# Weight-chunk streaming on the sync queue: static unrolling, a semaphore per chunk, and no limit on loads in flight

A Trainium2 kernel in raw Bass, reviewed for correctness before it was run.

## The reference

~~~python
import numpy as np
import jax
import jax.numpy as jnp
def _softmax(x, axis=-1):
    return jax.nn.softmax(x, axis=axis)
def _gelu(x):
    return jax.nn.gelu(x, approximate=True)
def _silu(x):
    return jax.nn.silu(x)
def _sigmoid(x):
    return jax.nn.sigmoid(x)
def _layernorm(x, axis=-1, eps=1e-05):
    m = jnp.mean(x, axis=axis, keepdims=True)
    v = jnp.var(x, axis=axis, keepdims=True)
    return (x - m) / jnp.sqrt(v + eps)
def _scatter_add(tgt, idx, src, axis=0):
    return tgt.at[idx].add(src)
def _segment_sum(src, seg, n):
    return jax.ops.segment_sum(src, seg, n)
kernel_name = 'mk_adaln_ffn_d1_seqx_r4_291817'
def setup_inputs(seed: int=0):
    np.random.seed(seed)
    _w = jnp.asarray
    def _rec_inputs():
        import jax
        import jax.numpy as jnp
        _rk = jax.random.key(seed)
        x = 7.22e-05 + 1 * jax.random.normal(jax.random.fold_in(_rk, 1), (2, 1024, 256), jnp.float32)
        _lenS = 1024 - jax.random.randint(jax.random.fold_in(_rk, 7), (2,), 0, max(1, 1024 // 4) + 1, jnp.int32)
        _lenS2 = 1024 - jax.random.randint(jax.random.fold_in(_rk, 8), (2,), 0, max(1, 1024 // 4) + 1, jnp.int32)
        cond_8 = jax.random.uniform(jax.random.fold_in(_rk, 11), (2, 8), jnp.float32, 0.0, 0.999837)
        return (x, cond_8)
    x, cond_8 = _rec_inputs()
    def _L0_cond_setup():
        import jax, jax.numpy as jnp
        import numpy as np
        key = jax.random.key(seed)
        k1, k2, k3, k4, k5 = jax.random.split(key, 5)
        B, N, T, O, G = (32, 64, 256, 256, 8)
        x = jax.random.normal(k1, (B, N, T), dtype=jnp.float32)
        y = jax.random.uniform(k2, (B, G), dtype=jnp.float32)
        weight = jax.random.normal(k3, (G, O, T), dtype=jnp.float32) * (1.0 / np.sqrt(T))
        mask = jax.random.uniform(k4, (O, T), dtype=jnp.float32)
        bias = jax.random.normal(k5, (O,), dtype=jnp.float32)
        return {'x': x, 'y': y, 'weight': weight, 'mask': mask, 'bias': bias}
    _L0_cond_all = _L0_cond_setup()
    _L0_cond_in = {k: v for k, v in _L0_cond_all.items() if k in ('weight', 'mask', 'bias')}
    del _L0_cond_all
    def _L0_ffn_setup():
        import jax, jax.numpy as jnp
        import numpy as np
        B, S, D, H, E = (4, 512, 256, 1024, 8)
        key = jax.random.key(seed)
        ks = jax.random.split(key, 8)
        s_d = 1.0 / np.sqrt(D)
        s_h = 1.0 / np.sqrt(H)
        return {'x': jax.random.normal(ks[0], (B, S, D), dtype=jnp.float32), 'gate_w': jax.random.uniform(ks[1], (E, D), jnp.float32, -s_d, s_d), 'gate_b': jax.random.uniform(ks[2], (E,), jnp.float32, -s_d, s_d), 'w1': jax.random.uniform(ks[3], (E, H, D), jnp.float32, -s_d, s_d), 'b1': jax.random.uniform(ks[4], (E, H), jnp.float32, -s_d, s_d), 'w2': jax.random.uniform(ks[5], (E, D, H), jnp.float32, -s_h, s_h), 'b2': jax.random.uniform(ks[6], (E, D), jnp.float32, -s_h, s_h)}
    _L0_ffn_all = _L0_ffn_setup()
    _L0_ffn_in = {k: v for k, v in _L0_ffn_all.items() if k in ('gate_w', 'gate_b', 'w1', 'b1', 'w2', 'b2')}
    del _L0_ffn_all
    return {'x': x, 'cond_8': cond_8, 'L0_cond_weight': _L0_cond_in['weight'], 'L0_cond_mask': _L0_cond_in['mask'], 'L0_cond_bias': _L0_cond_in['bias'], 'L0_ffn_gate_w': _L0_ffn_in['gate_w'], 'L0_ffn_gate_b': _L0_ffn_in['gate_b'], 'L0_ffn_w1': _L0_ffn_in['w1'], 'L0_ffn_b1': _L0_ffn_in['b1'], 'L0_ffn_w2': _L0_ffn_in['w2'], 'L0_ffn_b2': _L0_ffn_in['b2']}
def reference(x, cond_8, L0_cond_weight, L0_cond_mask, L0_cond_bias, L0_ffn_gate_w, L0_ffn_gate_b, L0_ffn_w1, L0_ffn_b1, L0_ffn_w2, L0_ffn_b2):
    import jax
    import jax.numpy as jnp
    def _L0_cond_ref(x, y, weight, mask, bias):
        import jax, jax.numpy as jnp
        import numpy as np
        masked_w = weight * mask[None, :, :]
        w_bot = jnp.einsum('bg,got->bot', y, masked_w)
        return jnp.einsum('bnt,bot->bno', x, w_bot) + bias
    def _L0_ffn_ref(x, gate_w, gate_b, w1, b1, w2, b2):
        import jax, jax.numpy as jnp
        import numpy as np
        B, S, D, H, E = (4, 512, 256, 1024, 8)
        b, s, d = x.shape
        xf = x.reshape(-1, d)
        logits = xf @ gate_w.T + gate_b
        top1 = jnp.argmax(logits, axis=-1)
        out = jnp.zeros_like(xf)
        n_experts = w1.shape[0]
        for e in range(n_experts):
            h = jax.nn.relu(xf @ w1[e].T + b1[e])
            y = h @ w2[e].T + b2[e]
            out = out + jnp.where((top1 == e)[:, None], y, jnp.zeros((), y.dtype))
        return out.reshape(b, s, d)
    x = x + _L0_ffn_ref(_L0_cond_ref(x, cond_8, L0_cond_weight, L0_cond_mask, L0_cond_bias), L0_ffn_gate_w, L0_ffn_gate_b, L0_ffn_w1, L0_ffn_b1, L0_ffn_w2, L0_ffn_b2)
    return x
_drawn_inputs = setup_inputs
def setup_inputs(seed=0):
    import zlib
    import numpy as np
    out = dict(_drawn_inputs(seed))
    spreads = {}
    factors = {'L0_ffn_b1': 4.216, 'L0_ffn_b2': 3.278}
    for name, (base, spread) in spreads.items():
        noise = np.random.default_rng([zlib.crc32(name.encode()), seed]).standard_normal(out[name].shape)
        drawn = base * np.exp(spread * noise) if base else spread * noise
        out[name] = jnp.asarray(drawn.astype(out[name].dtype))
    for name, factor in factors.items():
        out[name] = (out[name] * factor).astype(out[name].dtype)
    return out
~~~

## The kernel before

This version passed the check below.

~~~python
from contextlib import ExitStack
import concourse.bass as bass
from concourse import mybir
ALU = mybir.AluOpType
ACT = mybir.ActivationFunctionType
AX = mybir.AxisListType
F32 = mybir.dt.float32
F16 = mybir.dt.float16
BF16 = mybir.dt.bfloat16
I32 = mybir.dt.int32
P = 128
B, S, D = 2, 1024, 256
E, H, G = 8, 1024, 8
TOK = B * S
TT = TOK // P
TPB = S // P
KD = D // P
KH = H // P
SLOT_TILES = TOK // P + E - 1
ST = SLOT_TILES + 1
NT = SLOT_TILES + 3
CW = KD * D
CH = 1024
CPL = D * H // P // CH
CPE = 2 * CPL
CHUNKS = E * CPE
AHEAD = 4
LOADED = 2 * CPE
EARLY = 4
PER_TILE = 2
WSCALE = 64.0
RING = 6
HALF = KH * P // 2
SURE = TOK // P
LOOPS = (SURE - 2) // RING
AFTER = 2 + LOOPS * RING
STORES = ((0, 6), (6, 10), (10, 13), (13, 15), (15, 16))
assert EARLY == AHEAD
X16_PLACE = CHUNKS - LOADED
IN_FLIGHT = 3
WARM = 8
EP = 32
CG = P // EP
FIRST_STORES = 2
XC = S // CG
def build(nc, x_t, x_rows, cond_y, cond_w, cond_mask, cond_bias, gate_t, gate_b, w_all, b1, b2, out):
    both_rows = nc.dram_tensor("both_rows", [TOK, 2 * D], F32, kind="Internal").ap()
    with ExitStack() as ctx:
        def sb(name, shape, dt=F32):
            return ctx.enter_context(nc.sbuf_tensor(name, shape, dt))
        def sem(name):
            return ctx.enter_context(nc.semaphore(name))
        wsp = sb("wsp", [P, (CHUNKS + AHEAD) * 2 * CH], F16)
        def place32(n):
            return wsp[:, bass.ds(n * 2 * CH, 2 * CH)].bitcast(F32)
        def hi_of(n):
            return wsp[:, bass.ds(n * 2 * CH, CH)]
        def lo_of(n):
            return wsp[:, bass.ds(n * 2 * CH + CH, CH)]
        at = (CHUNKS + AHEAD - 2 * CPE) * 2 * CH
        condw = wsp[:, at:at + CPE * 2 * CH].bitcast(F32).rearrange("p (g n) -> p g n", g=G)
        at += CPE * 2 * CH
        xT = wsp[:, at:at + CPE * 2 * CH].bitcast(F32).rearrange("p (k n) -> p k n", k=KD)
        x16 = wsp[:, X16_PLACE * 2 * CH:(X16_PLACE + 4) * 2 * CH].rearrange("p (a k n) -> p a k n", a=2, k=KD)
        stage = sb("stage", [P, TT * D + 5 * CW])
        xf = stage[:, 0:TT * D].rearrange("p (t n) -> p t n", n=D)
        at = TT * D
        wbot = stage[:, at:at + 2 * CW].rearrange("p (b k n) -> p b k n", b=B, k=KD)
        oh_slot = stage[:, at:at + TT * P // 2].bitcast(F16).rearrange("p (t n) -> p t n", t=TT)
        at += 2 * CW
        w_t = stage[:, at:at + 2 * CW].bitcast(F16).rearrange("p (b a n) -> p b a n", b=B, a=2)
        at += 2 * CW
        mask = stage[:, at:at + CW]
        w1s = stage[:, 0:2 * CPL * CH].bitcast(F16).rearrange("p (b n) -> p b n", b=2)
        hT = sb("hT", [P, 2, 2, KH * P], F16)
        tables = hT[:, :, :, :].rearrange("p b a n -> p (b a n)").bitcast(F32)
        y_diag = tables[:, 0:G * P].rearrange("p (g n) -> p g n", g=G)
        taken = [0]
        def table(words):
            taken[0] += words
            assert taken[0] <= 2 * KH * P
            return tables[:, taken[0] - words:taken[0]]
        logits_t = table(B * XC)
        pick = table(TT * E).rearrange("p (t e) -> p t e", e=E)
        per_tile = table(E * TT)
        upto = table(E * TT).rearrange("p (e t) -> p e t", e=E)
        place = table(E * TT).rearrange("p (e t) -> p e t", e=E)
        sel = table(TT * ST).rearrange("p (t n) -> p t n", n=ST)
        tok_rhs = table(TT * ST // 2).bitcast(F16).rearrange("p (t n) -> p t n", n=ST)
        past = table(NT * E).rearrange("p (t e) -> p t e", e=E)
        b2_all = sb("b2_all", [P, E, D])
        y_all = sb("y_all", [P, B * G])
        gate = sb("gate", [P, KD, CG * EP])
        bias_col = sb("bias_col", [P, KD])
        gate_w = sb("gate_w", [P, B, KD * EP])
        logit_bias = sb("logit_bias", [P, 1])
        gate_bias = sb("gate_bias", [P, 1])
        b1_col = sb("b1_col", [P, E * KH])
        ident = sb("ident", [P, P])
        ones = sb("ones", [P, E * TT])
        before = sb("before", [P, P], BF16)
        ones_h = sb("ones_h", [P, P], BF16)
        iota_r = sb("iota_r", [P, P], F16)
        e_less_8 = sb("e_less_8", [P, E])
        tile_no = sb("tile_no", [P, ST])
        tile_at = sb("tile_at", [P, NT])
        usual_goal = sb("usual_goal", [P, NT])
        tok_no = sb("tok_no", [P, TT])
        best = sb("best", [P, TT])
        first = sb("first", [P, TT])
        oh = sb("oh", [P, E, TT], BF16)
        count = sb("count", [P, E])
        padded_i = sb("padded_i", [P, 2, E], I32)
        padded = sb("padded", [P, E])
        ends = sb("ends", [P, E])
        offs = sb("offs", [P, 3, E])
        slot_f = sb("slot_f", [P, TT])
        slot_i = sb("slot_i", [P, 3, TT], I32)
        slot_lo = sb("slot_lo", [P, TT])
        slot_hi = sb("slot_hi", [P, TT])
        warm = sb("warm", [P, 1])
        tok_of_slot = sb("tok_of_slot", [P, ST], I32)
        tile_e = sb("tile_e", [P, NT])
        goal_f = sb("goal_f", [P, 2, NT])
        same = sb("same", [P, NT])
        packed = sb("packed", [P, 4, ST])
        tile_expert = sb("tile_expert", [P, ST], I32)
        tile_plan = sb("tile_plan", [P, ST], I32)
        tiles_used = sb("tiles_used", [P, 2], I32)
        rows_in = sb("rows_in", [P, RING, 2 * D])
        xg, res = rows_in[:, :, 0:D], rows_in[:, :, D:2 * D]
        xs = sb("xs", [P, 2, 2, D], F16)
        psum = ctx.enter_context(nc.psum_tensor("psum", [P, 8, 512], F32))
        ps_prefix = psum[:, 0, 0:E * TT]
        ps_xT = [psum[:, 7 * n, 0:D] for n in range(2)]
        ps_wT = [psum[:, 1, :], psum[:, 2, :]]
        ps_gate = [psum[:, 3, 0:KD * EP], psum[:, 0, 0:KD * EP]]
        ps_gate_bias = psum[:, 7, 0:1]
        ps_logits_t = [psum[:, 5 + b, 0:XC] for b in range(B)]
        ps_logits = psum[:, 3, 0:TT * EP]
        ps_wbot1 = psum[:, 4, :]
        ps_count, ps_tok = psum[:, 0, E * TT:2 * E * TT], psum[:, 0, 2 * E * TT:2 * E * TT + ST]
        ps_rows = [psum[:, 4 + n, 0:D] for n in range(4)]
        ps_h = [[psum[:, 1 + 2 * n + q, :] for q in range(2)] for n in range(2)]
        ps_y = [psum[:, 5 + n, 0:D] for n in range(2)]
        ld_y, ld_mask, ld_small, ld_b1, ld_b2 = map(sem, ["ld_y", "ld_mask", "ld_small", "ld_b1", "ld_b2"])
        ld_cw = [sem(f"ld_cw{n}") for n in range(4)]
        ld_x = [sem(f"ld_x{n}") for n in range(B)]
        ld_chunk = [sem(f"ld_chunk{n}") for n in range(CPE)]
        landed = sem("landed")
        consts = sem("consts")
        pool_step = sem("pool_step")
        y_diag_ready = sem("y_diag_ready")
        wbot1_ps = sem("wbot1_ps")
        wbot0_ready = sem("wbot0_ready")
        wbot1_ready = sem("wbot1_ready")
        wT_ps = sem("wT_ps")
        wT_ready = sem("wT_ready")
        wT_lo_ready = sem("wT_lo_ready")
        x16_hi_ready = sem("x16_hi_ready")
        x16_lo_ready = [sem(f"x16_lo_ready{n}") for n in range(4)]
        primed = sem("primed")
        y_seeded = sem("y_seeded")
        h_seeded = sem("h_seeded")
        gate_ps = sem("gate_ps")
        gate_w_ready = sem("gate_w_ready")
        gate_bias_ps = sem("gate_bias_ps")
        logit_bias_ready = sem("logit_bias_ready")
        logits_t_ps = sem("logits_t_ps")
        logits_t_ready = sem("logits_t_ready")
        logits_ps = sem("logits_ps")
        rows_ps = sem("rows_ps")
        rows_ready = sem("rows_ready")
        rows_stored = [sem(f"rows_stored{n}") for n in range(len(STORES))]
        hi_ready = sem("hi_ready")
        lo_late = sem("lo_late")
        oh_ready = sem("oh_ready")
        rank_ps = sem("rank_ps")
        dve_step = sem("dve_step")
        tok_rhs_ready = sem("tok_rhs_ready")
        tok_ps = sem("tok_ps")
        experts_known = sem("experts_known")
        routed = sem("routed")
        x_in = [sem(f"x_in{n}") for n in range(RING)]
        x_stored = sem("x_stored")
        stored = [sem(f"stored{n}") for n in range(RING)]
        xT_ps = sem("xT_ps")
        xhi_ready = sem("xhi_ready")
        xlo_ready = sem("xlo_ready")
        w1_ready = sem("w1_ready")
        h_ps = sem("h_ps")
        hhi_ready = sem("hhi_ready")
        hlo_ready = sem("hlo_ready")
        y_ps = sem("y_ps")
        y_ready = sem("y_ready")
        N_CONST = 10
        RANKS_AFTER = 3
        HIGH_AFTER = (2, 6, 10)
        def quarter(q):
            return slice(q * TOK // 4, (q + 1) * TOK // 4)
        def late(i, n):
            return not isinstance(i, int) or i >= n
        class Plan:
            def __init__(self, eng, i):
                word = eng.value_load(tile_plan[0:1, bass.ds(i + 1, 1)], min_val=0, max_val=(1 << 18) - 1)
                self.expert, self.next_expert = word & 7, (word >> 3) & 7
                self.goal, self.next_goal = (word >> 6) & 31, (word >> 11) & 31
                self.same, self.next_same = (word >> 16) & 1, (word >> 17) & 1
        def following_plan(eng, i, plan):
            return None if isinstance(i, int) and i == SLOT_TILES - 1 else Plan(eng, i + 1)
        def split_chunks(eng, split, done, goal):
            more = goal - done
            with eng.If(more > 0):
                with eng.Fori(0, more) as m:
                    split(nc.s_assert_within(done + m, 0, CHUNKS - EARLY - 1, skip_runtime_bounds_check_because=
                                             "done + m < goal, which is at most CHUNKS - EARLY"))
            with eng.Else():
                eng.nop()
        def if_used(eng, used, i, work):
            if not isinstance(i, int) or i < SURE:
                work()
            elif i < SLOT_TILES:
                with eng.If(used > i):
                    work()
                with eng.Else():
                    eng.nop()
        def load_used(eng):
            return eng.value_load(tiles_used[0:1, 1:2], min_val=SURE, max_val=SLOT_TILES)
        def slot_tiles(eng, tile, plans=True):
            plan = tile(0, 0, 0, 1, plans and Plan(eng, 0))
            tile(1, 1, 1, 1, plan)
            with eng.Fori(0, LOOPS) as j:
                plan = plans and Plan(eng, RING * j + 2)
                for u in range(RING):
                    plan = tile(RING * j + 2 + u, u % 2, (2 + u) % RING, j + 1 + (2 + u) // RING, plan)
            plan = plans and Plan(eng, AFTER)
            for i in range(AFTER, SLOT_TILES):
                plan = tile(i, i % 2, i % RING, i // RING + 1, plan)
        block = ctx.enter_context(nc.Block())
        @block.sync
        def _(sp):
            sp.dma_start(y_all[:, :], cond_y.partition_broadcast(P)).then_inc(ld_y, 16)
            for n in range(4):
                sp.dma_start(condw[:, 2 * n:2 * n + 2, :], cond_w[n]).then_inc(ld_cw[n], 16)
            sp.dma_start(mask, cond_mask).then_inc(ld_mask, 16)
            for b in range(B):
                sp.dma_start(xT[:, :, b * S:(b + 1) * S], x_t[:, :, b * S:(b + 1) * S]).then_inc(ld_x[b], 16)
            def load_chunk(e, q):
                src = w_all[bass.ds(e, 1), :, q * CH:(q + 1) * CH].rearrange("o p n -> (o p) n")
                sp.dma_start(place32(e * CPE + q + AHEAD), src).then_inc(ld_chunk[q], 16)
            def confirm(q, turn):
                sp.wait_ge(ld_chunk[q], 16 * turn)
                sp.sem_inc(landed, 1)
            def store_rows(n):
                t, end = STORES[n]
                sp.wait_ge(rows_ready, end)
                sp.dma_start(both_rows[t * P:end * P, 0:D].rearrange("(t p) d -> p t d", p=P),
                             xf[:, t:end, :]).then_inc(rows_stored[n], 16)
            for q in range(CPE):
                load_chunk(0, q)
            for e in range(1, LOADED // CPE):
                for q in range(CPE):
                    confirm(q, e)
                    load_chunk(e, q)
            for n in range(len(STORES)):
                store_rows(n)
            for q in range(CPE):
                confirm(q, LOADED // CPE)
            sp.wait_ge(x_in[0], 16)
            sp.wait_ge(wbot0_ready, 1)
            sp.wait_ge(wbot1_ready, 1)
            sp.wait_ge(rows_ps, TT)
            for n in range(len(STORES)):
                sp.wait_ge(rows_stored[n], 16)
            for q in range(IN_FLIGHT):
                load_chunk(LOADED // CPE, q)
            sp.dma_start(b2_all[:, :, :], b2.partition_broadcast(P)).then_inc(ld_b2, 16)
            with sp.Fori(LOADED // CPE, E - 1) as e:
                for q in range(CPE):
                    confirm(q, e + 1)
                    load_chunk(e + (q + IN_FLIGHT) // CPE, (q + IN_FLIGHT) % CPE)
            for q in range(CPE):
                confirm(q, E)
                if q + IN_FLIGHT < CPE:
                    load_chunk(E - 1, q + IN_FLIGHT)
        @block.gpsimd
        def _(pool):
            g = nc.gpsimd
            g.memset(ident[:, :], 0.0).then_inc(pool_step, 1)
            g.memset(ones_h[:, :], 1.0).then_inc(pool_step, 1)
            pool.wait_ge(pool_step, 2)
            g.affine_select(out=ident[:, :], in_=ident[:, :], compare_op=ALU.not_equal, fill=1.0, base=0,
                            pattern=[[-1, P]], channel_multiplier=1).then_inc(consts, 1)
            g.memset(ones[:, :], 1.0).then_inc(consts, 1)
            g.affine_select(out=before[:, :], in_=ones_h[:, :], compare_op=ALU.is_gt, fill=0.0, base=0,
                            pattern=[[1, P]], channel_multiplier=-1).then_inc(consts, 1)
            def iota(t, pattern, base=0, cm=0):
                g.iota(t, pattern, base=base, channel_multiplier=cm,
                       allow_small_or_imprecise_dtypes=True).then_inc(consts, 1)
            iota(iota_r[:, :], [[1, P]])
            iota(e_less_8[:, :], [[1, E]], base=-E)
            iota(tile_no[:, :], [[1, ST]])
            iota(tile_at[:, :], [[P, NT]], base=-P)
            iota(tok_no[:, :], [[P, TT]], base=-TOK, cm=1)
            iota(usual_goal[:, :], [[PER_TILE, NT]], base=-2 * PER_TILE)
            g.memset(same[:, :], 0.0).then_inc(consts, 1)
            g.memset(rows_in[:, :, :], 0.0).then_inc(pool_step, 1)
            def token(i):
                return bass.IndirectOffsetOnAxis(ap=tok_of_slot[:, i:i + 1], axis=0)
            def gather(i):
                if i >= RING:
                    pool.wait_ge(stored[i % RING], 16 * (i // RING))
                g.indirect_dma_start(rows_in[:, i % RING, :], None, both_rows, token(i),
                                     bounds_check=TOK - 1, oob_is_err=False).then_inc(x_in[i % RING], 16)
            def scatter(i):
                pool.wait_ge(y_ready, i + 1)
                g.indirect_dma_start(out, token(i), res[:, i % RING, :], None,
                                     bounds_check=TOK - 1, oob_is_err=False).then_inc(stored[i % RING], 16)
            pool.wait_ge(pool_step, 3)
            for n in range(len(STORES)):
                pool.wait_ge(rows_stored[n], 16)
            pool.wait_ge(routed, 1)
            pool.wait_ge(x_stored, 32)
            for i in range(RING):
                gather(i)
            pool.wait_ge(experts_known, 1)
            used = load_used(pool)
            for i in range(SLOT_TILES):
                if_used(pool, used, i, lambda: scatter(i))
                if i >= 1:
                    if_used(pool, used, i + RING - 1, lambda: gather(i + RING - 1))
            for i in range(SURE - RING, SLOT_TILES):
                if_used(pool, used, i, lambda: pool.wait_ge(stored[i % RING], 16 * (i // RING + 1)))
        @block.scalar
        def _(act):
            a = nc.scalar
            act.dma_start(gate[:, :, :], gate_t).then_inc(ld_small, 16)
            act.dma_start(bias_col[:, :], cond_bias.rearrange("(k p) -> p k", p=P),
                          allow_slow_non_contiguous=True).then_inc(ld_small, 16)
            act.dma_start(b1_col[:, :], b1).then_inc(ld_b1, 16)
            act.dma_start(gate_bias[:, :], gate_b).then_inc(ld_small, 16)
            act.wait_ge(consts, 1)
            a.copy(warm[:, :], ident[:, 0:1])
            act.wait_ge(ld_y, 16)
            for n in range(G):
                a.mul(y_diag[:, n, :], ident[:, :], y_all[:, G + n:G + n + 1]).then_inc(y_diag_ready, 1)
            def x_high(q):
                act.wait_ge(ld_x[q // 2], 16)
                part = quarter(q)
                a.copy(x16[:, 0, :, part], xT[:, :, part]).then_inc(x16_hi_ready, 1)
            def w_t_out(b):
                act.wait_ge(wT_ps, b + 1)
                a.mul(w_t[:, b, 0, :], ps_wT[b], WSCALE).then_inc(wT_ready, 1)
            def high(n):
                act.wait_ge(landed, n + 1)
                a.mul(hi_of(n), place32(n + AHEAD), WSCALE).then_inc(hi_ready, 1)
            act.wait_ge(ld_small, 48)
            act.wait_ge(gate_bias_ps, 1)
            a.activation(logit_bias[:, :], ps_gate_bias, ACT.Identity, bias=gate_bias[:, 0:1]).then_inc(logit_bias_ready, 1)
            def x_store(h):
                part = slice(h * TOK // 2, (h + 1) * TOK // 2)
                act.dma_start(both_rows[part, D:2 * D].rearrange("(t p) d -> p t d", p=P),
                              x_rows[part, :].rearrange("(t p) d -> p t d", p=P)).then_inc(x_stored, 16)
            for q in range(4):
                x_high(q)
            x_store(0)
            high(0)
            w_t_out(0)
            w_t_out(1)
            x_store(1)
            for t in range(TT):
                act.wait_ge(rows_ps, t + 1)
                a.mul(xf[:, t, :], ps_rows[t % 4], 1.0 / WSCALE).then_inc(rows_ready, 1)
                if t in HIGH_AFTER:
                    high(1 + HIGH_AFTER.index(t))
            def high_late(m):
                act.wait_ge(landed, m + EARLY + 1)
                act.wait_ge(lo_late, m + 1)
                a.mul(hi_of(m + EARLY), place32(m + EARLY + AHEAD), WSCALE).then_inc(hi_ready, 1)
            act.wait_ge(experts_known, 1)
            def x_hi(i, b):
                act.wait_ge(xT_ps, i + 1)
                if late(i, 2):
                    act.wait_ge(h_ps, 2 * i - 2)
                for k in range(KD):
                    last = a.activation(xs[:, b, 0, k * P:(k + 1) * P], ps_xT[b][:, k * P:(k + 1) * P], ACT.Identity,
                                        bias=bias_col[:, k:k + 1])
                last.then_inc(xhi_ready, 1)
            def seed_h(i, b, e):
                if late(i, 2):
                    act.wait_ge(hlo_ready, 2 * i - 2)
                a.mul(psum[:, 1 + 2 * b:3 + 2 * b, :].rearrange("p q (c n) -> p (q c) n", n=P),
                      b1_col[:, bass.ds(e * KH, KH)].unsqueeze(2).to_broadcast([P, KH, P]), WSCALE).then_inc(h_seeded, 1)
            def seed_y(i, b, e):
                if late(i, 2):
                    act.wait_ge(y_ready, i - 1)
                a.mul(ps_y[b], b2_all[:, bass.ds(e, 1), :].rearrange("p a n -> p (a n)"),
                      WSCALE * WSCALE).then_inc(y_seeded, 1)
            def h_hi(i, b):
                if late(i, 2):
                    act.wait_ge(y_ps, i - 1)
                for q in range(2):
                    act.wait_ge(h_ps, 2 * i + q + 1)
                    a.activation(hT[:, b, 0, q * HALF:(q + 1) * HALF], ps_h[b][q], ACT.Relu).then_inc(hhi_ready, 1)
            used = load_used(act)
            plan = Plan(act, -1)
            act.wait_ge(ld_b1, 16)
            act.wait_ge(primed, 1)
            x_hi(0, 0)
            seed_h(0, 0, plan.next_expert)
            split_chunks(act, high_late, 0, plan.goal)
            split_chunks(act, high_late, plan.goal, plan.next_goal)
            def tile(i, b, r, turn, plan):
                if_used(act, used, i + 1, lambda: x_hi(i + 1, 1 - b))
                if_used(act, used, i + 2, lambda: split_chunks(act, high_late, plan.goal, plan.next_goal))
                next_plan = following_plan(act, i, plan)
                if_used(act, used, i + 1, lambda: seed_h(i + 1, 1 - b, plan.next_expert))
                if_used(act, used, i, lambda: h_hi(i, b))
                if not late(i, 1):
                    act.wait_ge(ld_b2, 16)
                if_used(act, used, i, lambda: seed_y(i, b, plan.expert))
                return next_plan
            slot_tiles(act, tile)
        @block.vector
        def _(dve):
            v = nc.vector
            step = [0]
            def then(ins):
                ins.then_inc(dve_step, 1)
                step[0] += 1
                dve.wait_ge(dve_step, step[0])
            dve.wait_ge(ld_y, 16)
            acc = wbot[:, 0, :, :].rearrange("p k n -> p (k n)")
            for n in range(G):
                if n % 2 == 0:
                    dve.wait_ge(ld_cw[n // 2], 16)
                if n == 0:
                    then(v.tensor_scalar(acc, condw[:, 0, :], y_all[:, 0:1], None, ALU.mult))
                else:
                    then(v.scalar_tensor_tensor(acc, condw[:, n, :], y_all[:, n:n + 1], acc, ALU.mult, ALU.add))
            dve.wait_ge(ld_mask, 16)
            v.tensor_tensor(acc, acc, mask, ALU.mult).then_inc(wbot0_ready, 1)
            dve.wait_ge(wbot1_ps, 1)
            v.tensor_tensor(wbot[:, 1, :, :].rearrange("p k n -> p (k n)"), ps_wbot1, mask, ALU.mult).then_inc(wbot1_ready, 1)
            def logits_t_out(b):
                dve.wait_ge(logits_t_ps, b + 1)
                v.tensor_scalar(logits_t[:, b * XC:(b + 1) * XC], ps_logits_t[b], logit_bias[:, 0:1], None,
                                ALU.add).then_inc(logits_t_ready, 1)
            def x_low(q):
                dve.wait_ge(x16_hi_ready, q + 1)
                part = quarter(q)
                v.tensor_tensor(x16[:, 1, :, part], xT[:, :, part], x16[:, 0, :, part],
                                ALU.subtract).then_inc(x16_lo_ready[q], 1)
            def w_t_low(b):
                dve.wait_ge(wT_ready, b + 1)
                v.scalar_tensor_tensor(w_t[:, b, 1, :], ps_wT[b], WSCALE, w_t[:, b, 0, :],
                                       ALU.mult, ALU.subtract).then_inc(wT_lo_ready, 1)
            def gate_w_out(b):
                dve.wait_ge(gate_ps, b + 1)
                v.tensor_copy(gate_w[:, b, :], ps_gate[b]).then_inc(gate_w_ready, 1)
            gate_w_out(0)
            gate_w_out(1)
            x_low(0)
            x_low(1)
            dve.wait_ge(logit_bias_ready, 1)
            logits_t_out(0)
            x_low(2)
            logits_t_out(1)
            x_low(3)
            w_t_low(0)
            def low(n):
                dve.wait_ge(hi_ready, n + 1)
                v.scalar_tensor_tensor(lo_of(n), place32(n + AHEAD), WSCALE, hi_of(n),
                                       ALU.mult, ALU.subtract).then_inc(lo_late, 1)
            def low_late(m):
                dve.wait_ge(hi_ready, m + EARLY + 1)
                v.scalar_tensor_tensor(lo_of(m + EARLY), place32(m + EARLY + AHEAD), WSCALE, hi_of(m + EARLY),
                                       ALU.mult, ALU.subtract).then_inc(lo_late, 1)
            def over_e(t):
                return t.unsqueeze(2).to_broadcast([P, TT, E])
            e_bc = e_less_8[:, :].unsqueeze(1).to_broadcast([P, TT, E])
            dve.wait_ge(logits_ps, 1)
            logits = ps_logits.rearrange("p (t e) -> p t e", e=EP)[:, :, 0:E]
            dve.wait_ge(consts, N_CONST)
            then(v.tensor_reduce(best[:, :], logits, AX.X, ALU.max))
            then(v.tensor_tensor(pick[:, :, :], logits, over_e(best[:, :]), ALU.is_equal))
            then(v.tensor_tensor(pick[:, :, :], pick[:, :, :], e_bc, ALU.mult))
            then(v.tensor_reduce(first[:, :], pick[:, :, :], AX.X, ALU.min))
            v.tensor_tensor(oh[:, :, :].rearrange("p e t -> p t e"), e_bc, over_e(first[:, :]),
                            ALU.is_equal).then_inc(oh_ready, 1)
            w_t_low(1)
            dve.wait_ge(rank_ps, 1)
            then(v.tensor_copy(per_tile[:, :], ps_count))
            v.tensor_reduce(count[:, :], per_tile[:, :].rearrange("p (e t) -> p e t", e=E), AX.X, ALU.add)
            upto_f = upto[:, :, :].rearrange("p e t -> p (e t)")
            then(v.tensor_tensor_scan(upto_f, ones[:, 0:E * TT], per_tile[:, :], 0.0, ALU.mult, ALU.add))
            then(v.tensor_scalar(padded_i[:, 0, :], count[:, :], float(P - 1), None, ALU.add))
            then(v.tensor_scalar(padded_i[:, 1, :], padded_i[:, 0, :], -P, None, ALU.bitwise_and))
            then(v.tensor_copy(padded[:, :], padded_i[:, 1, :]))
            v.tensor_tensor(offs[:, 1, :], upto[:, :, TT - 1], count[:, :], ALU.subtract)
            then(v.tensor_tensor_scan(ends[:, :], ones[:, 0:E], padded[:, :], 0.0, ALU.mult, ALU.add))
            then(v.tensor_tensor(offs[:, 0, :], ends[:, :], padded[:, :], ALU.subtract))
            then(v.tensor_tensor(offs[:, 2, :], offs[:, 0, :], offs[:, 1, :], ALU.subtract))
            place_f = place[:, :, :].rearrange("p e t -> p (e t)")
            then(v.tensor_tensor(place_f, upto_f, per_tile[:, :], ALU.subtract))
            then(v.tensor_tensor(place_f, ps_prefix, place_f, ALU.add))
            then(v.tensor_tensor(place[:, :, :], place[:, :, :], offs[:, 2, :].unsqueeze(2).to_broadcast([P, E, TT]), ALU.add))
            then(v.tensor_tensor(place[:, :, :], place[:, :, :], oh[:, :, :], ALU.mult))
            then(v.tensor_reduce(slot_f[:, :], place[:, :, :].rearrange("p e t -> p t e"), AX.X, ALU.add))
            then(v.tensor_copy(slot_i[:, 0, :], slot_f[:, :]))
            v.tensor_scalar(slot_i[:, 1, :], slot_i[:, 0, :], P - 1, None, ALU.bitwise_and)
            then(v.tensor_scalar(slot_i[:, 2, :], slot_i[:, 0, :], 7, None, ALU.logical_shift_right))
            v.tensor_copy(slot_lo[:, :], slot_i[:, 1, :])
            then(v.tensor_copy(slot_hi[:, :], slot_i[:, 2, :]))
            then(v.tensor_tensor(sel[:, :, :], tile_no[:, :].unsqueeze(1).to_broadcast([P, TT, ST]),
                                 slot_hi[:, :].unsqueeze(2).to_broadcast([P, TT, ST]), ALU.is_equal))
            v.tensor_tensor(tok_rhs[:, :, :], sel[:, :, :], tok_no[:, :].unsqueeze(2).to_broadcast([P, TT, ST]),
                            ALU.mult).then_inc(tok_rhs_ready, 1)
            for t in range(TT):
                v.tensor_scalar(oh_slot[:, t, :], iota_r[:, :], slot_lo[:, t:t + 1], None, ALU.is_equal).then_inc(tok_rhs_ready, 1)
            low(0)
            low(1)
            dve.wait_ge(tok_ps, 1)
            v.tensor_scalar(tok_of_slot[:, :], ps_tok, float(TOK), None, ALU.add).then_inc(routed, 1)
            then(v.tensor_tensor(past[:, :, :], ends[:, :].unsqueeze(1).to_broadcast([P, NT, E]),
                                 tile_at[:, :].unsqueeze(2).to_broadcast([P, NT, E]), ALU.is_le))
            then(v.tensor_reduce(tile_e[:, :], past[:, :, :], AX.X, ALU.add))
            then(v.tensor_scalar(tile_e[:, :], tile_e[:, :], float(E - 1), None, ALU.min))
            v.tensor_copy(tile_expert[:, :], tile_e[:, 1:1 + ST])
            then(v.tensor_scalar(goal_f[:, 0, :], tile_e[:, :], float(CPE), float(CPE - EARLY), ALU.mult, ALU.add))
            then(v.tensor_tensor(goal_f[:, 0, :], goal_f[:, 0, :], usual_goal[:, :], ALU.max))
            then(v.tensor_scalar(goal_f[:, 1, :], goal_f[:, 0, :], float(CHUNKS - EARLY), 0.0, ALU.min, ALU.max))
            v.tensor_tensor(same[:, 2:NT], tile_e[:, 2:NT], tile_e[:, 0:NT - 2], ALU.is_equal)
            then(v.tensor_scalar(tiles_used[:, 0:1], ends[:, E - 1:E], 1.0, None, ALU.mult))
            v.tensor_scalar(tiles_used[:, 1:2], tiles_used[:, 0:1], 7, None, ALU.logical_shift_right)
            v.scalar_tensor_tensor(packed[:, 0, :], tile_e[:, 1:1 + ST], 8.0, tile_e[:, 0:ST], ALU.mult, ALU.add)
            then(v.scalar_tensor_tensor(packed[:, 1, :], goal_f[:, 1, 2:2 + ST], 32.0, goal_f[:, 1, 1:1 + ST], ALU.mult, ALU.add))
            v.scalar_tensor_tensor(packed[:, 2, :], packed[:, 1, :], 64.0, packed[:, 0, :], ALU.mult, ALU.add)
            then(v.scalar_tensor_tensor(packed[:, 3, :], same[:, 1:1 + ST], 2.0, same[:, 0:ST], ALU.mult, ALU.add))
            then(v.scalar_tensor_tensor(tile_plan[:, :], packed[:, 3, :], 65536.0, packed[:, 2, :], ALU.mult, ALU.add))
            v.nop().then_inc(experts_known, 1)
            dve.wait_ge(experts_known, 1)
            dve.wait_ge(tok_ps, 1)
            def w1_into(b, expert):
                v.tensor_copy(w1s[:, b, :], wsp[:, bass.ds(expert * (CPE * 2 * CH), CPL * 2 * CH)]).then_inc(w1_ready, 1)
            def w1_copy(i, b, plan):
                dve.wait_ge(lo_late, plan.goal + AHEAD)
                if late(i, 2):
                    dve.wait_ge(h_ps, 2 * i - 2)
                    with dve.If(plan.next_same == 0):
                        w1_into(b, plan.next_expert)
                    with dve.Else():
                        dve.wait_ge(w1_ready, i)
                        dve.nop().then_inc(w1_ready, 1)
                else:
                    w1_into(b, plan.next_expert)
            def x_lo(i, b):
                dve.wait_ge(xhi_ready, i + 1)
                for k in range(KD):
                    last = v.scalar_tensor_tensor(xs[:, b, 1, k * P:(k + 1) * P], ps_xT[b][:, k * P:(k + 1) * P],
                                                  bias_col[:, k:k + 1], xs[:, b, 0, k * P:(k + 1) * P],
                                                  ALU.add, ALU.subtract)
                last.then_inc(xlo_ready, 1)
            def h_lo(i, b):
                for q in range(2):
                    dve.wait_ge(hhi_ready, 2 * i + q + 1)
                    v.scalar_tensor_tensor(hT[:, b, 1, q * HALF:(q + 1) * HALF], ps_h[b][q], 0.0,
                                           hT[:, b, 0, q * HALF:(q + 1) * HALF], ALU.max, ALU.subtract).then_inc(hlo_ready, 1)
            def y_out(i, b, r):
                dve.wait_ge(y_ps, i + 1)
                v.scalar_tensor_tensor(res[:, r, :], ps_y[b], 1.0 / (WSCALE * WSCALE), res[:, r, :],
                                       ALU.mult, ALU.add).then_inc(y_ready, 1)
            used = load_used(dve)
            plan = Plan(dve, -1)
            for n in range(FIRST_STORES):
                dve.wait_ge(rows_stored[n], 16)
            dve.wait_ge(lo_late, CPL)
            with dve.If(plan.next_expert == 0):
                w1_into(0, 0)
            with dve.Else():
                dve.nop()
            low(2)
            low(3)
            x_lo(0, 0)
            for n in range(FIRST_STORES, len(STORES)):
                dve.wait_ge(rows_stored[n], 16)
            split_chunks(dve, low_late, 0, plan.goal)
            with dve.If(plan.next_expert > 0):
                w1_copy(0, 0, plan)
            with dve.Else():
                dve.nop()
            split_chunks(dve, low_late, plan.goal, plan.next_goal)
            def tile(i, b, r, turn, plan):
                if_used(dve, used, i + 1, lambda: w1_copy(i + 1, 1 - b, plan))
                if_used(dve, used, i + 1, lambda: x_lo(i + 1, 1 - b))
                if late(i, 2):
                    if_used(dve, used, i - 2, lambda: y_out(i - 2, b, (r - 2) % RING))
                if_used(dve, used, i + 2, lambda: split_chunks(dve, low_late, plan.goal, plan.next_goal))
                next_plan = following_plan(dve, i, plan)
                if_used(dve, used, i, lambda: h_lo(i, b))
                return next_plan
            slot_tiles(dve, tile)
            for i in (SLOT_TILES - 2, SLOT_TILES - 1):
                if_used(dve, used, i, lambda: y_out(i, i % 2, i % RING))
        @block.tensor
        def _(pe):
            t_ = nc.tensor
            def turn_w(b):
                pe.wait_ge([wbot0_ready, wbot1_ready][b], 1)
                for kt in range(KD):
                    for ko in range(KD):
                        last = t_.transpose(ps_wT[b][:, kt * D + ko * P:kt * D + ko * P + P],
                                            wbot[:, b, ko, kt * P:kt * P + P], ident[:, :])
                last.then_inc(wT_ps, 1)
            def fold_gate(b):
                for kt in range(KD):
                    for ko in range(KD):
                        last = t_.matmul(ps_gate[b][:, kt * EP:(kt + 1) * EP], wbot[:, b, ko, kt * P:kt * P + P],
                                         gate[:, ko, 0:EP], start=(ko == 0), stop=(ko == KD - 1))
                last.then_inc(gate_ps, 1)
            def rows(t):
                b = t // TPB
                if t % TPB == 0:
                    pe.wait_ge(wT_ready, b + 1)
                    pe.wait_ge(wT_lo_ready, b + 1)
                if t % (TT // 4) == 0:
                    pe.wait_ge(x16_lo_ready[t // (TT // 4)], 1)
                if t >= 4:
                    pe.wait_ge(rows_ready, t - 3)
                for k in range(KD):
                    for xp, wp in ((0, 0), (0, 1), (1, 0)):
                        last = t_.matmul(ps_rows[t % 4], x16[:, xp, k, t * P:(t + 1) * P],
                                         w_t[:, b, wp, k * D:(k + 1) * D], start=(k + xp + wp == 0),
                                         stop=(k == KD - 1 and xp == 1))
                last.then_inc(rows_ps, 1)
            def gate_logits(b):
                pe.wait_ge(ld_x[b], 16)
                pe.wait_ge(gate_w_ready, b + 1)
                tokens = xT[:, :, b * S:(b + 1) * S].rearrange("p k (h j n) -> p k j h n", j=CG, n=P)
                for k in range(KD):
                    for j in range(CG):
                        last = t_.matmul(ps_logits_t[b][j * EP:(j + 1) * EP, :], gate_w[:, b, k * EP:(k + 1) * EP],
                                         tokens[:, k, j, :, :], start=(k == 0), stop=(k == KD - 1))
                last.then_inc(logits_t_ps, 1)
            def turn_logits(b):
                pe.wait_ge(logits_t_ready, b + 1)
                for h in range(XC // P):
                    n = b * XC + h * P
                    last = t_.transpose(ps_logits[:, n:n + P], logits_t[:, n:n + P], ident[:, :])
                return last
            def keep_clock_up(n):
                for _ in range(n):
                    t_.matmul(psum[:, 6, :], ones_h[:, :], ones_h[:, :].unsqueeze(1).to_broadcast([P, 4, P]),
                              start=True, stop=True)
            pe.wait_ge(consts, 2)
            keep_clock_up(WARM)
            for n in range(G):
                pe.wait_ge(y_diag_ready, n + 1)
                if n % 2 == 0:
                    pe.wait_ge(ld_cw[n // 2], 16)
                last = t_.matmul(ps_wbot1, y_diag[:, n, :], condw[:, n, :], start=(n == 0), stop=(n == G - 1))
            last.then_inc(wbot1_ps, 1)
            pe.wait_ge(ld_small, 48)
            for ko in range(KD):
                last = t_.matmul(ps_gate_bias, gate[:, ko, :], bias_col[:, ko:ko + 1], start=(ko == 0), stop=(ko == KD - 1))
            last.then_inc(gate_bias_ps, 1)
            pe.wait_ge(wbot0_ready, 1)
            fold_gate(0)
            pe.wait_ge(wbot1_ready, 1)
            fold_gate(1)
            gate_logits(0)
            gate_logits(1)
            turn_w(0)
            turn_logits(0)
            turn_logits(1).then_inc(logits_ps, 1)
            turn_w(1)
            for t in range(RANKS_AFTER):
                rows(t)
            pe.wait_ge(oh_ready, 1)
            pe.wait_ge(consts, N_CONST)
            oh_f = oh[:, :, :].rearrange("p e t -> p (e t)")
            t_.matmul(ps_prefix, before[:, :], oh_f, start=True, stop=True)
            t_.matmul(ps_count, ones_h[:, :], oh_f, start=True, stop=True).then_inc(rank_ps, 1)
            for t in range(RANKS_AFTER, TT):
                rows(t)
            for t in range(TT):
                pe.wait_ge(tok_rhs_ready, t + 2)
                last = t_.matmul(ps_tok, oh_slot[:, t, :], tok_rhs[:, t, :], start=(t == 0), stop=(t == TT - 1))
            last.then_inc(tok_ps, 1)
            pe.wait_ge(rows_ready, TT)
            for bank in range(1, 7):
                last = t_.matmul(psum[:, bank, :], ones_h[:, :], ones_h[:, :].unsqueeze(1).to_broadcast([P, 4, P]),
                                 start=True, stop=True)
            last.then_inc(primed, 1)
            pe.wait_ge(routed, 1)
            keep_clock_up(14)
            pe.wait_ge(experts_known, 1)
            def turn_x(i, b, r, turn):
                pe.wait_ge(x_in[r], 16 * turn)
                if late(i, 2):
                    pe.wait_ge(xlo_ready, i - 1)
                for k in range(KD):
                    last = t_.transpose(ps_xT[b][:, k * P:(k + 1) * P], xg[:, r, k * P:(k + 1) * P], ident[:, :])
                last.then_inc(xT_ps, 1)
            def layer1(i, b):
                pe.wait_ge(w1_ready, i + 1)
                pe.wait_ge(xlo_ready, i + 1)
                pe.wait_ge(h_seeded, i + 1)
                for c in range(KH):
                    o = ps_h[b][c // 4][:, (c % 4) * P:(c % 4 + 1) * P]
                    for k in range(KD):
                        for wp, xp in ((0, 0), (0, 1), (1, 0)):
                            w = k * 2 * CH + wp * CH + c * P
                            last = t_.matmul(o, w1s[:, b, w:w + P], xs[:, b, xp, k * P:(k + 1) * P],
                                             start=False, stop=(c % 4 == 3 and k == KD - 1 and wp == 1),
                                             skip_group_check=True)
                    if c % 4 == 3:
                        last.then_inc(h_ps, 1)
            def layer2(i, b):
                e = pe.value_load(tile_expert[0:1, bass.ds(i, 1)], min_val=0, max_val=E - 1)
                pe.wait_ge(y_seeded, i + 1)
                for c in range(KH):
                    if c % 4 == 0:
                        pe.wait_ge(hlo_ready, 2 * i + c // 4 + 1)
                    chunk = CPL + c * D // CH
                    high = wsp[:, bass.ds(e * (CPE * 2 * CH) + chunk * 2 * CH + c * D % CH, D)]
                    low = wsp[:, bass.ds(e * (CPE * 2 * CH) + chunk * 2 * CH + CH + c * D % CH, D)]
                    for hp, w in ((0, high), (1, high), (0, low)):
                        last = t_.matmul(ps_y[b], hT[:, b, hp, c * P:(c + 1) * P], w,
                                         start=False, stop=(c == KH - 1 and w is low), skip_group_check=True)
                last.then_inc(y_ps, 1)
            used = load_used(pe)
            turn_x(0, 0, 0, 1)
            def tile(i, b, r, turn, plan=None):
                if_used(pe, used, i + 1, lambda: turn_x(i + 1, 1 - b, (r + 1) % RING, turn + (1 if r == RING - 1 else 0)))
                if_used(pe, used, i, lambda: layer1(i, b))
                if late(i, 1):
                    if_used(pe, used, i - 1, lambda: layer2(i - 1, 1 - b))
            slot_tiles(pe, tile, plans=False)
            i = SLOT_TILES - 1
            if_used(pe, used, i, lambda: layer2(i, i % 2))
def kernel(x, cond_8, L0_cond_weight, L0_cond_mask, L0_cond_bias, L0_ffn_gate_w, L0_ffn_gate_b,
           L0_ffn_w1, L0_ffn_b1, L0_ffn_w2, L0_ffn_b2):
    import numpy as np
    import concourse.bacc as bacc
    from concourse.bass_utils import run_bass_kernel_spmd
    def c(a):
        return np.ascontiguousarray(a)
    def padded_gate(a):
        return np.tile(np.pad(a, ((0, 0), (0, EP - E))), (1, CG))
    x, y, cw, cm, cb, gw, gb, w1, b1, w2, b2 = map(np.asarray, (
        x, cond_8, L0_cond_weight, L0_cond_mask, L0_cond_bias, L0_ffn_gate_w, L0_ffn_gate_b,
        L0_ffn_w1, L0_ffn_b1, L0_ffn_w2, L0_ffn_b2))
    rows = x.reshape(TOK, D)
    w1_l = w1.transpose(0, 2, 1).reshape(E, KD, P, H).transpose(0, 2, 1, 3).reshape(E, P, D * H // P)
    w2_l = w2.transpose(0, 2, 1).reshape(E, KH, P, D).transpose(0, 2, 1, 3).reshape(E, P, D * H // P)
    arrays = {
        "x_t": c(rows.T.reshape(KD, P, TOK).transpose(1, 0, 2)),
        "x_rows": c(rows),
        "cond_y": c(y.reshape(B * G)),
        "cond_w": c(cw.reshape(4, 2, KD, P, D).transpose(0, 3, 1, 2, 4).reshape(4, P, 2, CW)),
        "cond_mask": c(cm.reshape(KD, P, D).transpose(1, 0, 2).reshape(P, CW)),
        "cond_bias": c(cb),
        "gate_t": padded_gate(gw.T).reshape(KD, P, CG * EP).transpose(1, 0, 2).copy(),
        "gate_b": padded_gate(gb[None, :]).reshape(P, 1),
        "w_all": c(np.concatenate([w1_l, w2_l], axis=2)),
        "b1": c(b1.reshape(E * KH, P).T),
        "b2": c(b2),
    }
    nc = bacc.Bacc("TRN2", target_bir_lowering=False, num_devices=1)
    args = [nc.dram_tensor(n, a.shape, mybir.dt.from_np(a.dtype), kind="ExternalInput").ap() for n, a in arrays.items()]
    out = nc.dram_tensor("out", (TOK, D), F32, kind="ExternalOutput").ap()
    build(nc, *args, out)
    r = run_bass_kernel_spmd(nc, [arrays], core_ids=[0])
    return r.results[0]["out"].reshape(B, S, D)
~~~

## The change

The 32 expert-weight chunks are now loaded by statically addressed DMAs, each with its own completion semaphore, in place of four rotating semaphores and a runtime loop. Once the staging areas that alias the weight buffer are free, the sync engine queues all 24 remaining chunk loads back to back. It then confirms them in order through `landed`. This keeps the DMA engines fed without a wait between loads and removes the loop from the sync engine.

~~~diff
--- before.py
+++ after.py
@@ -36,9 +36,8 @@
 AFTER = 2 + LOOPS * RING
 STORES = ((0, 6), (6, 10), (10, 13), (13, 15), (15, 16))
 assert EARLY == AHEAD
 X16_PLACE = CHUNKS - LOADED
-IN_FLIGHT = 3
 WARM = 8
 EP = 32
 CG = P // EP
 FIRST_STORES = 2
@@ -145,9 +144,9 @@
         ps_y = [psum[:, 5 + n, 0:D] for n in range(2)]
         ld_y, ld_mask, ld_small, ld_b1, ld_b2 = map(sem, ["ld_y", "ld_mask", "ld_small", "ld_b1", "ld_b2"])
         ld_cw = [sem(f"ld_cw{n}") for n in range(4)]
         ld_x = [sem(f"ld_x{n}") for n in range(B)]
-        ld_chunk = [sem(f"ld_chunk{n}") for n in range(CPE)]
+        ld_chunk = [sem(f"ld_chunk{n}") for n in range(CHUNKS)]
         landed = sem("landed")
         consts = sem("consts")
         pool_step = sem("pool_step")
         y_diag_ready = sem("y_diag_ready")
@@ -244,46 +243,41 @@
                 sp.dma_start(condw[:, 2 * n:2 * n + 2, :], cond_w[n]).then_inc(ld_cw[n], 16)
             sp.dma_start(mask, cond_mask).then_inc(ld_mask, 16)
             for b in range(B):
                 sp.dma_start(xT[:, :, b * S:(b + 1) * S], x_t[:, :, b * S:(b + 1) * S]).then_inc(ld_x[b], 16)
-            def load_chunk(e, q):
-                src = w_all[bass.ds(e, 1), :, q * CH:(q + 1) * CH].rearrange("o p n -> (o p) n")
-                sp.dma_start(place32(e * CPE + q + AHEAD), src).then_inc(ld_chunk[q], 16)
-            def confirm(q, turn):
-                sp.wait_ge(ld_chunk[q], 16 * turn)
+            def load_chunk(n):
+                e, q = n // CPE, n % CPE
+                sp.dma_start(place32(n + AHEAD), w_all[e, :, q * CH:(q + 1) * CH]).then_inc(ld_chunk[n], 16)
+            def confirm(n):
+                sp.wait_ge(ld_chunk[n], 16)
                 sp.sem_inc(landed, 1)
             def store_rows(n):
                 t, end = STORES[n]
                 sp.wait_ge(rows_ready, end)
                 sp.dma_start(both_rows[t * P:end * P, 0:D].rearrange("(t p) d -> p t d", p=P),
                              xf[:, t:end, :]).then_inc(rows_stored[n], 16)
-            for q in range(CPE):
-                load_chunk(0, q)
-            for e in range(1, LOADED // CPE):
-                for q in range(CPE):
-                    confirm(q, e)
-                    load_chunk(e, q)
+            for n in range(CPE):
+                load_chunk(n)
+            for n in range(CPE, LOADED):
+                confirm(n - CPE)
+                load_chunk(n)
             for n in range(len(STORES)):
                 store_rows(n)
-            for q in range(CPE):
-                confirm(q, LOADED // CPE)
+            for n in range(LOADED - CPE, LOADED):
+                confirm(n)
             sp.wait_ge(x_in[0], 16)
             sp.wait_ge(wbot0_ready, 1)
             sp.wait_ge(wbot1_ready, 1)
             sp.wait_ge(rows_ps, TT)
             for n in range(len(STORES)):
                 sp.wait_ge(rows_stored[n], 16)
-            for q in range(IN_FLIGHT):
-                load_chunk(LOADED // CPE, q)
+            for n in range(LOADED, LOADED + CPE):
+                load_chunk(n)
             sp.dma_start(b2_all[:, :, :], b2.partition_broadcast(P)).then_inc(ld_b2, 16)
-            with sp.Fori(LOADED // CPE, E - 1) as e:
-                for q in range(CPE):
-                    confirm(q, e + 1)
-                    load_chunk(e + (q + IN_FLIGHT) // CPE, (q + IN_FLIGHT) % CPE)
-            for q in range(CPE):
-                confirm(q, E)
-                if q + IN_FLIGHT < CPE:
-                    load_chunk(E - 1, q + IN_FLIGHT)
+            for n in range(LOADED + CPE, CHUNKS):
+                load_chunk(n)
+            for n in range(LOADED, CHUNKS):
+                confirm(n)
         @block.gpsimd
         def _(pool):
             g = nc.gpsimd
             g.memset(ident[:, :], 0.0).then_inc(pool_step, 1)
~~~

## The check

The check is the build for the chip, then a run in the instruction-level simulator with its race detector on. The run must end, and the outputs must be finite and agree with the reference within bounds. The ways it can end:

A. it passes
B. a data race: two accesses to the same memory (SBUF, PSUM or DRAM) that nothing orders, a PSUM bank conflict among them
C. a semaphore race: a wait that different increments can meet, or an increment or clear that is not ordered with a wait and can change what the wait sees
D. deadlock or hang: instructions wait on each other for ever, whether the build finds the cycle, the simulator stops, or the run times out
E. NaN or inf turns up in an output or on the way
F. wrong values: finite, but they differ from the reference by more than the check allows
G. a read of memory that was never written or still holds another tile's data, or an access out of bounds
H. the build refuses the kernel: no space, an operand or instruction that the hardware rules do not allow, or a check of the builder such as low-precision accumulation
I. the chip stops the program with an error

## The review, before the run

**Sizes.** `CPL` = 256·1024/128/1024 = 2, so `CPE` = 4, `CHUNKS` = 32, `LOADED` = 8 and `AHEAD` = 4. `wsp` has 36 places. Chunk n lands raw in place n+4, and its split halves go to place n.

**Reuse of aliased places (highest risk).** `x16` occupies places 24–27, `condw` 28–31 and `xT` 32–35. Chunks 20–31 overwrite them, now without pacing.
- The first eight chunks only reach places 4–11, so they alias nothing.
- Every later load still follows `sp.wait_ge(wbot0_ready, 1)`, `sp.wait_ge(wbot1_ready, 1)` and `sp.wait_ge(rows_ps, TT)`.
- `condw`: `wbot0_ready` follows the DVE chain. `wbot1_ready` follows `wbot1_ps`, which follows the PE reads.
- `xT` and `x16`: ACT's `x_high` feeds `x16_hi_ready`, DVE's `x_low` feeds `x16_lo_ready`, and PE's `rows` feeds `rows_ps`. `gate_logits` reads `xT` earlier on PE, and matmuls complete in order.
- The removed `confirm` calls between loads waited only for the sync engine's own DMAs. They ordered nothing against another engine, so removing them loses no needed edge.

**Raw place against split place.** Place p receives one raw DMA (chunk p−4) and later `hi_of(p)`/`lo_of(p)`.
- `high_late(m)` waits `landed >= m + EARLY + 1` for its source.
- It also waits `lo_late >= m + 1`, so the raw chunk m it overwrites has landed and been split.
- Loading far ahead is safe because no two chunk DMAs share a place.

**Semaphore values.** Each `ld_chunk[n]` gets one increment of 16 and one wait for 16, so no other DMA can satisfy the wait. This matters because 24 loads are now in flight: the Trainium skill's "DMA: Bandwidth & Descriptors" page says completions are not FIFO and advises one semaphore per in-flight slot. Keeping four rotating semaphores would have been wrong here.
- `landed`: chunks 0–3 are confirmed in the first loop, 4–7 after the row stores, and 8–31 at the end. That is 32 increments in chunk order by one engine.
- The largest wait is `landed >= 32`, at m = 27.

**Deadlock.** ACT's `high(0..3)` needs `landed` up to 4. Those increments precede the sync engine's first `rows_ready` wait, as before. The path to `x_in[0]` is unchanged: row stores, routing, gather. The 24 loads wait for no consumer of their own chunks, so issuing them before their confirms closes no cycle. `ld_b2` is still incremented once, now after four chunk loads instead of three, and ACT waits for it at tile 0.

**Indexing.** `w_all[e, :, q * CH:(q + 1) * CH]` with integer e is [128, 1024]. It selects the same bytes as the former one-wide slice plus rearrange. `place32(n + AHEAD)` equals the old `place32(e * CPE + q + AHEAD)`, and the old code already called it with Python integers for the first eight chunks. The last is place 35, inside `wsp`. No other use of `IN_FLIGHT` remains.

**Transfers.** Each chunk DMA is still 128 rows of 4 KiB with the same layout. Only the number outstanding grows, which can slow the gathers but not corrupt them.

**Numerics, PSUM, uninitialised reads.** Untouched. Chunk contents, split order and all compute are identical.

**Completion.** The sync engine confirms every chunk before it ends.

**Least trusted place.** `ld_chunk = [sem(f"ld_chunk{n}") for n in range(CHUNKS)]` raises the kernel's own semaphores from 78 to 106. The Trainium skill's overview page gives 256 per NeuronCore. 106 fits unless the builder reserves more than half of them. A cap on outstanding DMAs per queue would be the other surprise; the start of the kernel already issues 12 without a wait, against about 25 now.

Chances: A 0.86, B 0.03, C 0.01, D 0.02, E 0.005, F 0.01, G 0.005, H 0.05, I 0.01.

Forecast: A

## The result

The version passed the check. It also gave the right result on a Trainium2 chip.

## An earlier try

An earlier version of this change failed with a semaphore race:

~~~text
SemaphoreRace: SP (I-195) waits for semaphore $111 ld_chunk0 >= 48, which can be met by SP (I-103) (incremented it to 48) and also by SP (I-131) (incremented it to 128): on hardware the wait may pass after either.
~~~

From that version to this one:

~~~diff
--- before.py
+++ after.py
@@ -145,7 +145,7 @@
         ld_y, ld_mask, ld_small, ld_b1, ld_b2 = map(sem, ["ld_y", "ld_mask", "ld_small", "ld_b1", "ld_b2"])
         ld_cw = [sem(f"ld_cw{n}") for n in range(4)]
         ld_x = [sem(f"ld_x{n}") for n in range(B)]
-        ld_chunk = [sem(f"ld_chunk{n}") for n in range(CPE)]
+        ld_chunk = [sem(f"ld_chunk{n}") for n in range(CHUNKS)]
         landed = sem("landed")
         consts = sem("consts")
         pool_step = sem("pool_step")
@@ -244,42 +244,39 @@
             sp.dma_start(mask, cond_mask).then_inc(ld_mask, 16)
             for b in range(B):
                 sp.dma_start(xT[:, :, b * S:(b + 1) * S], x_t[:, :, b * S:(b + 1) * S]).then_inc(ld_x[b], 16)
-            def load_chunk(e, q):
-                src = w_all[bass.ds(e, 1), :, q * CH:(q + 1) * CH].rearrange("o p n -> (o p) n")
-                sp.dma_start(place32(e * CPE + q + AHEAD), src).then_inc(ld_chunk[q], 16)
-            def confirm(q, turn):
-                sp.wait_ge(ld_chunk[q], 16 * turn)
+            def load_chunk(n):
+                e, q = n // CPE, n % CPE
+                sp.dma_start(place32(n + AHEAD), w_all[e, :, q * CH:(q + 1) * CH]).then_inc(ld_chunk[n], 16)
+            def confirm(n):
+                sp.wait_ge(ld_chunk[n], 16)
                 sp.sem_inc(landed, 1)
             def store_rows(n):
                 t, end = STORES[n]
                 sp.wait_ge(rows_ready, end)
                 sp.dma_start(both_rows[t * P:end * P, 0:D].rearrange("(t p) d -> p t d", p=P),
                              xf[:, t:end, :]).then_inc(rows_stored[n], 16)
-            for q in range(CPE):
-                load_chunk(0, q)
-            for e in range(1, LOADED // CPE):
-                for q in range(CPE):
-                    confirm(q, e)
-                    load_chunk(e, q)
+            for n in range(CPE):
+                load_chunk(n)
+            for n in range(CPE, LOADED):
+                confirm(n - CPE)
+                load_chunk(n)
             for n in range(len(STORES)):
                 store_rows(n)
-            for q in range(CPE):
-                confirm(q, LOADED // CPE)
+            for n in range(LOADED - CPE, LOADED):
+                confirm(n)
             sp.wait_ge(x_in[0], 16)
             sp.wait_ge(wbot0_ready, 1)
             sp.wait_ge(wbot1_ready, 1)
             sp.wait_ge(rows_ps, TT)
             for n in range(len(STORES)):
                 sp.wait_ge(rows_stored[n], 16)
-            for q in range(CPE):
-                load_chunk(LOADED // CPE, q)
+            for n in range(LOADED, LOADED + CPE):
+                load_chunk(n)
             sp.dma_start(b2_all[:, :, :], b2.partition_broadcast(P)).then_inc(ld_b2, 16)
-            with sp.Fori(LOADED // CPE + 1, E) as e:
-                for q in range(CPE):
-                    load_chunk(e, q)
-            with sp.Fori(LOADED // CPE, E) as e:
-                for q in range(CPE):
-                    confirm(q, e + 1)
+            for n in range(LOADED + CPE, CHUNKS):
+                load_chunk(n)
+            for n in range(LOADED, CHUNKS):
+                confirm(n)
         @block.gpsimd
         def _(pool):
             g = nc.gpsimd
~~~

## Which parts matter

Each of these was run through the same check:

- the change without its part at lines 40 to 40 (from `IN_FLIGHT = 3`) of the kernel before: passed the check
- the change without its part at lines 149 to 149 (from `ld_chunk = [sem(f"ld_chunk{n}") for n in range(CPE)]`) of the kernel before: was refused by the build ("IndexError: list index out of range /   line 767, in kernel: build(nc, *args, out) /   line 239, in build: @block.sync")

## Why

The risky part is the sync engine's confirmation of chunks while many loads are in flight. After the staging areas are free, `for n in range(LOADED, LOADED + CPE):` and `for n in range(LOADED + CPE, CHUNKS):` issue 24 loads. No wait on a chunk falls between them, and only then does `for n in range(LOADED, CHUNKS):` confirm them.

**One semaphore per chunk decides the result.** `ld_chunk = [sem(f"ld_chunk{n}") for n in range(CHUNKS)]` gives each load its own counter. `confirm(n)` waits `sp.wait_ge(ld_chunk[n], 16)`, and exactly one DMA ever increments that counter, by 16. No other load can meet the wait.

The earlier try shows the slip. It queued the loads in the same way but kept four semaphores. `ld_chunk[0]` then served chunks 0, 4, 8 and so on to 28. Chunk 8's load brings it to 48 and chunk 28's load brings it to 128, and the wait `>= 48` for chunk 8 came after all of them had been issued. The tool reported those values: met by "SP (I-103) (incremented it to 48) and also by SP (I-131) (incremented it to 128)". A pass of that wait does not show that chunk 8 has landed.

**Why four semaphores were enough before.** In the kernel before, each load from chunk 11 on, chunk n+3, followed the confirm of chunk n; among the first eight, the load of chunk n+4 followed the confirm of chunk n, and all eight were confirmed before chunk 8 was loaded. The next load on the same semaphore, chunk n+4, therefore always came after chunk n's confirm, so each semaphore had at most one load in flight. Removing the pacing and adding the semaphores belong together.

**The runs with a part left out.** Leaving `IN_FLIGHT = 3` in place passed, because nothing reads it any more. Keeping the old `ld_chunk` list gave "IndexError: list index out of range": `ld_chunk[n]` runs past four entries. That run shows only that the new indexing needs the longer list. The race itself is shown by the earlier try.

**`landed` is a plain count.** ACT, the one engine that waits on it, reads `landed >= n + 1` as "chunks 0 to n are in". This holds because the sync engine confirms 0–3, then 4–7, then 8–31, each with `sp.sem_inc(landed, 1)`.

**Aliased staging.** `x16`, `condw` and `xT` lie in places 24 to 35, which chunks 20 to 31 overwrite. Those loads follow `sp.wait_ge(wbot0_ready, 1)`, `sp.wait_ge(wbot1_ready, 1)` and `sp.wait_ge(rows_ps, TT)`, which come after the last reads. Issuing these loads with the first eight, ahead of those waits and of `sp.wait_ge(x_in[0], 16)`, could let a DMA write under those reads (not run).

**No cycle.** The bulk loads wait, through the row path, only on consumers of chunks 0 to 3, and on no consumer of a later chunk. The first four confirms still come before the first wait for `rows_ready`, so ACT's `high(0)` to `high(3)` can run.

The evidence does not show whether the deeper queue is faster, nor how many loads could be outstanding before some other limit is met.

## On a chip

This version also gave the right result on a Trainium2 chip, so nothing is open for that run; that other timings or machines behave alike is not shown. The shared-semaphore form is the one to distrust there: the Trainium skill's "DMA: Bandwidth & Descriptors" page says a later DMA's early per-engine increments can fill the count an earlier one is waited on for. No chip run of the earlier try is shown.

## The review in hindsight

The forecast was right. The step that decided it was the paragraph on semaphore values: "Each `ld_chunk[n]` gets one increment of 16 and one wait for 16, so no other DMA can satisfy the wait." The review added that four rotating semaphores "would have been wrong here", and the earlier try's race message bears that out.

The order of the `landed` increments was closed by a count, and the waits that guard the aliased places by quoted lines. The semaphore count the review trusted least, 106, did not trouble the build.

One point was left thin. The review says the removed `confirm` calls "ordered nothing against another engine". It does not say that they had also kept each of the four semaphores to a single load in flight, which is why the old scheme was sound and why removing those waits needs the added semaphores.

## What to carry to other kernels

When a change removes waits between DMAs to put more in flight, count how many loads on each semaphore can be outstanding when a wait on it runs. If a later load can also meet the wait, the wait proves nothing about the earlier one: give each in-flight load its own semaphore, keep a confirm between two loads on the same one, or wait for all of them at once, as `act.wait_ge(ld_small, 48)` does for its three loads. Where a single counter stands for "the first n have arrived", check that it is incremented in the order its readers assume.
